# A change to a kernel

A Trainium2 kernel in raw Bass. Each change is traced through the code before it is run; then its result is given, and at the end why.

## The inputs

From the reference program:

~~~python
kernel_name = 'mk_xattn_ffn_d1_seqx_r4_91c804'
~~~

The reference program's inputs, by name, type and shape:

~~~text
x: float32 [4, 1024, 256]
ctx_1024: float32 [4, 77, 256]
mask_SxS2_ik0: int32 [1024, 77]
L0_xattn_Wq: float32 [256, 256]
L0_xattn_bq: float32 [256]
L0_xattn_Wk: float32 [256, 256]
L0_xattn_bk: float32 [256]
L0_xattn_Wv: float32 [256, 256]
L0_xattn_bv: float32 [256]
L0_xattn_Wo: float32 [256, 256]
L0_xattn_bo: float32 [256]
L0_ffn_gate_weight: float32 [32, 256]
L0_ffn_e_score_correction_bias: float32 [32]
L0_ffn_experts_gate_up: float32 [32, 256, 256]
L0_ffn_experts_down: float32 [32, 256, 128]
L0_ffn_shared_gate_w: float32 [256, 256]
L0_ffn_shared_up_w: float32 [256, 256]
L0_ffn_shared_down_w: float32 [256, 256]
~~~

## The kernel

This version passes the check below. Parts that the changes do not touch are left out, as marked.

~~~python
import concourse.bass as bass
from concourse import mybir
from contextlib import ExitStack
import itertools
import numpy as np
B, S, D = 4, 1024, 256
C, H, DH = 77, 16, 16
E, I, TOPK = 32, 128, 6
NG, GS, TOPG = 8, 4, 4
SI = 256
P = 128
KT = D // P
NT = B * S // P
SB = S // P
ROUTE_SCALE = 2.5
EPS = 1e-5
HC = H * C
NCH = -(-HC // P)
PV = DH + 1
HCOLS = 4 * C
MASKED = -float(2 ** 60)
REGION = B * S + P
SHARE = B * S // P
TAKEN, FIRST_TAKEN = -3.0e38, 3.0e38
ROWS = P + E * REGION
NTB = -(-((B * S * TOPK + E * (P - 1)) // P) // 16) * 16
RX = 12
RY = 8
YP = RY // 2
PARTS = (0, 4, 16, NT)
RG = 10
ADD0 = 24
OUT0 = ADD0 + 3
NPR = NTB // 2
UA, UB = 4, 8
WORK = 13056
PACED = NT - 3
OFFS = (2, 4, 6)
LATE = [t for t in range(NT) if t >= NT - B or t % ((NT - B) // B) in OFFS]
EARLY = [t for t in range(NT) if t not in LATE]
NPL = len(LATE) // 2
U0 = NT + 4 - NPL // 2
NX = len(LATE)
def chunk_head(c):
    return min(P * c // C, H - 3)
CONST = {}
def _const_layout():
    at = 0
    for name, n in (("ident", P), ("submask", 2), ("vmask", NCH * 3), ("half_neg", E), ("ones", P),
                    ("iota", E), ("regcol", 2), ("third", 3), ("tri", P), ("rep", HCOLS),
                    ("shares", E), ("step", 2 * NT + 2)):
        CONST[name] = (at, at + n)
        at += n
    return at
NCONST = _const_layout()
NFIRST = CONST["iota"][0]
def constants():
    c = np.zeros((P, NCONST + NTB), np.float32)
    def put(name, a):
        lo, hi = CONST[name]
        c[:, lo:hi] = a
    p = np.arange(P)[:, None]
    put("ident", np.eye(P))
    put("submask", (p % 32) // DH == np.arange(2)[None])
    vm = np.zeros((P, NCH, 3))
    for ch in range(NCH):
        row = ch * P + np.arange(P)
        for j in range(3):
            vm[:, ch, j] = (row // C == chunk_head(ch) + j) & (row < HC)
    put("vmask", vm.reshape(P, -1))
    put("iota", np.arange(E)[None])
    put("regcol", np.concatenate([P + REGION * p, E * (P + REGION * p) + p - (E - 1)], 1))
    c[:, NCONST:] = np.arange(NTB)[None] + 1
    put("third", p == np.arange(3)[None])
    put("half_neg", -0.5)
    put("tri", p < np.arange(P)[None])
    put("ones", 1.0)
    put("rep", p == np.arange(HCOLS)[None] % C)
    put("shares", np.where(p < (REGION - P * SHARE) // SHARE, 2 * SHARE, SHARE) * np.arange(E)[None]
# ... lines 80 to 86 left out
def build(nc, x, mask, wq, wk, wv, wo, bqk, bvo, ctx_t, gate_w, gate_b, egu, edn, sgu, sdn, const_in, ids_in, out):
    fp32, bf16, i32, u32 = mybir.dt.float32, mybir.dt.bfloat16, mybir.dt.int32, mybir.dt.uint32
    ALU, ACT, AX = mybir.AluOpType, mybir.ActivationFunctionType, mybir.AxisListType
    rows = nc.dram_tensor("rows", (ROWS, D), fp32, kind="Internal").ap()
    yrows = nc.dram_tensor("yrows", (NTB * P, D), fp32, kind="Internal").ap()
    tabd = nc.dram_tensor("tabd", (5, E, NT), fp32, kind="Internal").ap()
    with ExitStack() as ctx:
        def sb(name, shape, dt=fp32):
            return ctx.enter_context(nc.sbuf_tensor(name, shape, dt))
        S_ = {}
        def sem(name):
            S_[name] = ctx.enter_context(nc.semaphore(name))
            return S_[name]
# ... lines 100 to 164 left out
        bo_p = wgu[:, S:S + 3 * P]
        x1w = wdn[:, (E - NX) * D:]
        at = 0
        for shape in ([P, 2, D],) * 6 + ([P, 2, NCH * P], [P, NCH, P], [P, 4, D], [P, KT, D], [P, KT, D], [P, KT, E],
# ... lines 169 to 181 left out
        def late_pair(p):
            t0, t1 = LATE[2 * p:2 * p + 2]
            return store.rearrange("p (t d) -> p t d", t=NT)[:, t0:t1 + 1:t1 - t0, :]
        def x1_pair(p):
            t = LATE[2 * p]
            if t >= NT - B:
                return vbf[:, t - (NT - B):t - (NT - B) + 2, 0:D]
            return x1w[:, (B + 2 * p) * D:(B + 2 * p + 2) * D].rearrange("p (b d) -> p b d", b=2)
        def late_ps(p, part):
            return sc_ps[:, 2 * (1 - p % 2) + part, :]
# ... lines 192 to 223 left out
        bank = [ctx.enter_context(nc.psum_tensor(f"bank{i}", [P, 512], fp32)) for i in range(4, 8)]
        sc_ps = ctx.enter_context(nc.psum_tensor("sc_ps", [P, 4, 512], fp32))
# ... lines 226 to 240 left out
        VB = (4, 6, 7, 4, 6)
# ... lines 242 to 260 left out
        def need(eng, name, t, per=1):
            eng.wait_ge(S_[name], (t + 1) * per)
        def freed(eng, name, t, ring, per=1):
            if isinstance(t, int) and t < ring:
                return
            eng.wait_ge(S_[name], (t - (ring - 1)) * per)
        def stored(eng, m, s):
            if s:
                eng.wait_ge(scat[m], s * 16 * TOPK)
# ... lines 270 to 275 left out
        def const(name):
            lo, hi = CONST[name]
            return cst[:, lo:hi]
        block = ctx.enter_context(nc.Block())
        LEAD, LAG = 1, 6
        def over_tiles(step):
            for n in range(-LEAD, NT + LAG):
                def tile(lag, n=n):
                    t = n - lag
                    return (t, t % UA, t // B) if 0 <= t < NT else None
                step(tile, n)
        def at_tile(tile, lag, stage):
            got = tile(lag)
            if got is not None:
                stage(*got)
        def over_pairs(step):
            for n in range(-1, NPR + 2):
                def tile(lag, n=n):
                    i = n - lag
                    return (i, i % UB, i // UB) if 0 <= i < NPR else None
# ... lines 296 to 301 left out
        def stored_before(t):
            return min(NTB, ((t + 1) * P * TOPK + E * (P - 1)) // P)
        @block.sync
        def _(sp):
# ... lines 306 to 311 left out
                             x[:, s * P:(s + 1) * P, :].rearrange("b p d -> p b d")).then_inc(ld_x[s], 16)
                if s == 0:
                    sp.dma_start(cst[:, NFIRST:NCONST], const_in[:, NFIRST:NCONST]).then_inc(S_["ld_mask"], 16)
                    sp.dma_start(maskw[0:C, :], mask).then_inc(S_["ld_mask"], 16)
            sp.dma_start(jrow, const_in[:, NCONST:NCONST + NTB]).then_inc(S_["ld_s"], 16)
            need(sp, "pad_ready", 0)
            sp.dma_start(wsgu[:, :, :], sgu.rearrange("(k p) n -> p k n", p=P)).then_inc(S_["ld_s"], 16)
            sp.dma_start(wsdn[:, :, :], sdn.rearrange("(k p) n -> p k n", p=P)).then_inc(S_["ld_s"], 16)
            def ld_down(e0):
                sp.dma_start(wdn[:, e0 * D:(e0 + 4) * D].rearrange("p (e n) -> p e n", e=4),
                             edn[e0:e0 + 4].rearrange("e p n -> p e n")).then_inc(S_["ld_edn"], 16)
            def ld_experts(t, m, s):
                need(sp, "x1", t)
                if t == 0:
                    need(sp, "wg_free", 0)
                if t < E // 2:
                    e0 = 2 * t
                    sp.dma_start(wgu[:, e0 * 512:(e0 + 2) * 512].rearrange("p (e k n) -> p e k n", e=2, k=KT),
                                 egu[e0:e0 + 2].rearrange("e (k p) n -> p e k n", p=P)).then_inc(S_["ld_egu"], 16)
                elif t < E // 2 + (E - NX) // 4:
                    if t == E // 2:
                        sp.wait_ge(S_["kbd_ready"], 2)
                        need(sp, "vbd_ready", 0, B + NCH)
                        sp.wait_ge(S_["bo_parts"], 9)
                    ld_down(4 * t - 2 * E)
            ahead = rows[0:E * REGION, :].rearrange("(e r) d -> r e d", r=REGION)
            def st_pads(t, m, s):
                if t >= NT - E // 4:
                    e0 = 4 * (t - NT + E // 4)
                    sp.dma_start(ahead[0:P, e0:e0 + 4, :],
                                 padrow[:, :].unsqueeze(1).broadcast_to([P, 4, D])).then_inc(pads_st, 16)
            def step(tile, n):
                at_tile(tile, 0, ld_experts)
                at_tile(tile, 0, st_pads)
            over_tiles(step)
            need(sp, "sbase", len(EARLY) - 1)
            ld_down(E - NX)
            for i in range(1, NX // 4):
                sp.wait_ge(S_["base"], 2 * i)
                ld_down(E - NX + 4 * i)
            need(sp, "tab", 0)
            sp.dma_start(tabd.rearrange("q e t -> e q t"),
                         tab[0:E, NT:6 * NT].rearrange("e (q t) -> e q t", q=5)).then_inc(S_["tab_st"], 16)
            need(sp, "tab_st", 0, 16)
            sp.dma_start(pc[:, :, :], tabd[0:2].rearrange("q e t -> q (e t)").rearrange("q (p c) -> p q c", p=P)
                         ).then_inc(S_["tab_ld"], 16)
            sp.wait_ge(S_["table"], 2)
            sp.wait_ge(pads_st, 16 * E // 4)
            for one in scat:
                sp.wait_ge(one, 16 * TOPK * NT // 4)
            sp.wait_ge(S_["gap"], TOPK * PACED)
            starts = {}
            def ld_tile(j):
                if j % UB == 0:
                    for i, r in enumerate(load_table(mybir.EngineType.SP, 2, j, UB, ROWS - P)):
                        starts[j + i] = r
                if j >= RX:
                    need(sp, "xeT_ps", (j - RX) // 2)
                sp.dma_start(xe[:, j % RX, :], rows[bass.ds(starts.pop(j), P), :]).then_inc(ld_xe[j % RX], 16)
            def st_rows(j):
                need(sp, "ye", j // 2)
                if j >= RY:
                    sp.wait_ge(y_st[j % RY], 16 * (j // RY))
                sp.dma_start(yrows[j * P:(j + 1) * P, :],
                             ye[:, (j // 2) % YP, (j % 2) * D:(j % 2 + 1) * D]).then_inc(y_st[j % RY], 16)
            def st_out(t):
                need(sp, "part", t, TOPK)
                b, s = t % B, t // B
                sp.dma_start(out[b, s * P:(s + 1) * P, :], outb[:, t % 3, :]).then_inc(out_sts[t % 3], 16)
            def ld_bc(q, to):
                sp.dma_start(to.rearrange("p e t -> p (e t)"), tabd[q:q + 1].rearrange("q e t -> q (e t)").broadcast_to([P, E * NT])
                             ).then_inc(S_["bc_ld"], 16)
            for j in range(RX):
                ld_tile(j)
            need(sp, "base", NPL - 1)
            ld_bc(2, bcA)
            ld_bc(4, bcB)
            for n in range(OUT0 + NT * TOPK // 2):
                if n == 3:
                    need(sp, "yaddr", 1)
                    ld_bc(3, bcB)
                if n < NPR:
                    for j in (2 * n, 2 * n + 1):
                        st_rows(j)
                    for j in (2 * n + RX, 2 * n + RX + 1):
                        if j < NTB:
                            ld_tile(j)
                t, part = divmod(n - OUT0, TOPK // 2)
                if part == TOPK // 2 - 1 and t >= 0:
                    st_out(t)
            for i in range(3):
                sp.wait_ge(out_sts[i], 16 * len(range(i, NT, 3)))
        @block.gpsimd
        def _(pool):
            pool.memset(padrow[:, :], 0.0).then_inc(S_["pad_ready"], 1)
            pool.memset(probs[:, :, HC:NCH * P], 0.0).then_inc(S_["probs_zero"], 1)
            pool.memset(selcum[:, :], 0.0).then_inc(S_["selcum"], 1)
            pool.memset(gmax[:, NG:], FIRST_TAKEN).then_inc(S_["top_ends"], 1)
            pool.memset(masked[:, E:], FIRST_TAKEN).then_inc(S_["top_ends"], 1)
            need(pool, "ld_const", 0, 16)
            def inverse_part(i):
                mine = slice(PARTS[i], PARTS[i + 1])
                need(pool, "var1_ready", i)
                pool.tensor_tensor(rstd1[:, mine], tmp1[:, 0, mine], const("half_neg")[:, 0:PARTS[i + 1] - PARTS[i]],
                                   ALU.pow).then_inc(S_["rstd1_ready"], 1)
            inverse_part(0)
            inverse_part(1)
            def late_inverse(t, m, s):
                if t == 1:
                    inverse_part(2)
            gaps = itertools.count()
            def gap(dead):
                done = next(gaps)
                if done:
                    pool.wait_ge(S_["gap"], done)
                pool.memset(dead, 0.0).then_inc(S_["gap"], 1)
# ... lines 428 to 447 left out
            def step(tile, n):
                at_tile(tile, 0, inverse_std(NT - 1, NT))
                at_tile(tile, 3, scatter(0))
                at_tile(tile, 0, inverse_std(NT - 2, NT - 1))
                at_tile(tile, 3, scatter(1))
                at_tile(tile, 0, inverse_std(0, NT - 2))
                at_tile(tile, 0, late_inverse)
            over_tiles(step)
            def gather(t):
                n = stored_before(t)
                need(pool, "dest2", t)
                for k in range(TOPK):
# ... lines 460 to 470 left out
                    pool.indirect_dma_start(yg[:, g % RG, :], None, yrows[0:n * P, :],
                                            bass.IndirectOffsetOnAxis(ap=dest[:, t, k:k + 1], axis=0)
                                            ).then_inc(ld_y[g % RG], 16)
            need(pool, "base", NPL - 1)
            for t in range(NT):
                gather(t)
        @block.scalar
        def _(a):
# ... lines 479 to 488 left out
            def ev_v(pair):
                def stage(t, m, s):
                    if t == 0:
                        need(a, "v_ps", 2 * pair + 1)
                        a.activation(vrows[0:C, 2 * pair:2 * pair + 2, :].rearrange("p b d -> p (b d)"),
                                     bank[2 + pair][0:C, :], ACT.Copy).then_inc(S_["vrows"], 1)
                return stage
# ... lines 496 to 501 left out
            def ev_xT(t, m, s):
                need(a, "xT_ps", t)
                freed(a, "q_ps", t, 2)
                a.activation(xnT[:, m % 2, :].rearrange("p (k n) -> p k n", k=KT), xT_ps, ACT.Copy).then_inc(S_["xnT"], 1)
            def ev_q(t, m, s):
                need(a, "q_ps", t)
                freed(a, "scores", t, 2)
                for h in range(2):
                    last = a.activation(qT[:, m % 2, h * P:(h + 1) * P], q_ps[:, h * P:(h + 1) * P], ACT.Identity,
                                        bias=bias_qk[:, h:h + 1])
                last.then_inc(S_["qT"], 1)
            def exps(t, m, s):
                need(a, "score_sub", t)
                a.activation(probs[:, m % 2, 0:HC], probs[:, m % 2, 0:HC], ACT.Exp,
                             scale=float(DH) ** -0.5).then_inc(S_["probs"], 1)
            def ev_pT(f):
                def stage(t, m, s):
                    need(a, f"pT_ps{f}", t)
                    if t >= 1:
                        a.wait_ge(S_["pv"], 3 * (t - 1) + f + 1)
                    n = min(4, NCH - 4 * f)
                    a.activation(pTf[:, 4 * f * P:(4 * f + n) * P], pT_ps[f][:, 0:n * P], ACT.Copy).then_inc(S_[f"pT{f}"], 1)
                return stage
            def ev_oT(t, m, s):
                need(a, "oT_ps", t)
                freed(a, "y_ps", t, 2)
                a.activation(oT[:, m % 2, :], oT_ps, ACT.Copy).then_inc(S_["oT"], 1)
            def ev_x2T(t, m, s):
                need(a, "x2T_ps", t)
                a.activation(store[:, t * D:(t + 1) * D].rearrange("p (k n) -> p k n", k=KT), x2T_ps,
                             ACT.Copy).then_inc(S_["xn2T"], 1)
            def half_tanh(t, m, s):
                if t in EARLY:
                    need(a, "up_ps", EARLY.index(t))
                    a.activation(store[:, t * D:(t + 1) * D], gate_ps, ACT.Tanh, scale=0.5).then_inc(S_["th"], 1)
            def gate_exp(t, m, s):
                need(a, "logits", t)
                freed(a, "gate_add", t, 2)
                a.activation(gexp[:, m % 2, :], lg_ps, ACT.Exp, scale=-1.0).then_inc(S_["gate_exp"], 1)
            def late_tanh(p):
                need(a, "lup_ps", p)
                a.activation(late_pair(p), late_ps(p, 0).rearrange("p (b d) -> p b d", b=2), ACT.Tanh, scale=0.5).then_inc(S_["lth"], 1)
            def late_even(n):
                if U0 <= n < U0 + NPL // 2:
                    late_tanh(2 * (n - U0))
            def late_odd(n):
                if U0 < n <= U0 + NPL // 2:
                    late_tanh(2 * (n - U0) - 1)
            def step(tile, n):
                at_tile(tile, 2, ev_pT(1))
                at_tile(tile, 1, exps)
                at_tile(tile, 0, ev_q)
                at_tile(tile, 4, ev_x2T)
                at_tile(tile, 5, half_tanh)
                late_odd(n)
                at_tile(tile, -1, norm1)
                at_tile(tile, 1, ev_pT(2))
                at_tile(tile, 4, gate_exp)
                at_tile(tile, -1, ev_xT)
                at_tile(tile, -1, ev_v(0))
                at_tile(tile, -1, ev_v(1))
                at_tile(tile, 2, ev_oT)
                at_tile(tile, 1, ev_pT(0))
                late_even(n)
            over_tiles(step)
            for one in scat:
                a.wait_ge(one, 16 * TOPK * NT // 4)
            a.wait_ge(S_["ld_egu"], 16 * (E // 2))
            a.wait_ge(S_["table"], 2)
            def ev_xeT(i, m, q):
                need(a, "xeT_ps", i)
                freed(a, "gu_ps", i, 2)
                a.activation(xeT[:, m % 2, :], ps8[m % 2], ACT.Copy).then_inc(S_["xeT"], 1)
            def silu(i, m, q):
                need(a, "gu_ps", i)
                freed(a, "hid", i, 2)
                a.activation(act[:, m % 2, :].rearrange("p (w n) -> p w n", w=2),
                             ps8[2 + m % 2].rearrange("p (w n) -> p w n", w=2)[:, :, 0:I], ACT.Silu).then_inc(S_["act"], 1)
            named = {}
            def lay_weights(i, m, q):
                if m == 0:
                    for w, e in enumerate(load_table(mybir.EngineType.Activation, 0, 2 * i, 2 * UB, E - 1)):
                        if w % 2 == 1:
                            named[2 * i + w] = e
                freed(a, "gu_ps", i, 2)
                if i == 0:
                    need(a, "base", NPL - 1)
                a.activation(wst[1][m % 2], wgu[:, bass.ds(named.pop(2 * i + 1) * 512, 512)], ACT.Copy).then_inc(S_["laid1"], 1)
            def ev_ye(i, m, q):
                need(a, "ye_ps", i)
                if i == 0:
                    need(a, "base", NPL - 1)
                if i >= YP:
                    for w in range(2):
                        a.wait_ge(y_st[(2 * i + w) % RY], 16 * ((2 * i + w) // RY))
                a.activation(ye[:, i % YP, :], ps8[6 + m % 2], ACT.Copy).then_inc(S_["ye"], 1)
            def pstep(tile, n):
                at_tile(tile, -1, ev_xeT)
                at_tile(tile, -1, lay_weights)
                at_tile(tile, 0, silu)
                at_tile(tile, 1, ev_ye)
            over_pairs(pstep)
        @block.tensor
        def _(pe):
# ... lines 606 to 623 left out
            def v_last(t, m, s):
                if t == 0:
                    v_row(3)
            def v_chunks(c0, c1):
                def stage(t, m, s):
                    if t:
                        return
                    if c0 == 0:
                        need(pe, "vrows", 0, 2)
                    for c in range(c0, c1):
                        off, n0 = c * P % C, chunk_head(c) * DH
                        if c >= 6:
                            pe.wait_ge(S_["vbd_ready"], B + c // 2 * 2 - 4)
                        mm(vchunk[c].rearrange("p (b n) -> p b n", b=B), const("rep")[0:C, off:off + P],
                           vrows[0:C, :, n0:n0 + 3 * DH], start=True, stop=True).then_inc(S_["vchunk_ps"], 1)
                return stage
# ... lines 640 to 679 left out
            def tr_p(f):
                def stage(t, m, s):
                    if f == 0:
                        read_out(pe, "o", t, -1)
                    if f == 1:
                        read_out(pe, "gate_exp", t, -3)
                        if 1 <= t <= 2:
                            read_out(pe, "pT1", t, -1)
                    if f == 2:
                        need(pe, "probs", t)
                        if t == 0:
                            need(pe, "probs_zero", 0)
                            pe.wait_ge(S_["vbd_ready"], B + NCH)
                        read_out(pe, "x1", t, -2)
                        if 1 <= t <= 1:
                            read_out(pe, "pT2", t, -1)
                    for c in range(4 * f, min(4 * f + 4, NCH)):
                        last = nc.tensor.transpose(pT_ps[f][:, (c % 4) * P:(c % 4 + 1) * P],
                                                   probs[:, m % 2, c * P:(c + 1) * P], ident)
                    last.then_inc(S_[f"pT_ps{f}"], 1)
                return stage
            def pv(f):
                def stage(t, m, s):
                    need(pe, f"pT{f}", t)
                    if f == 0:
                        read_out(pe, "pT0", t, 0)
                    for c in range(4 * f, min(4 * f + 4, NCH)):
                        n0 = chunk_head(c) * PV
                        last = mm(pv_ps[:, n0:n0 + 3 * PV], pT[:, c, :], vbd[:, m, c, :, :].rearrange("p a b -> p (a b)"),
                                  start=c == 0, stop=c == NCH - 1, skip_group_check=True)
                    last.then_inc(S_["pv"], 1)
                return stage
# ... lines 712 to 764 left out
                last.then_inc(S_["up_ps"], 1)
            def dn(t, m, s):
                if t not in EARLY:
                    return
                need(pe, "hidt", EARLY.index(t), 2)
                need(pe, "score_sub0", t + 5)
                for k in range(KT):
                    last = mm(dn_ps, store[:, t * D + k * P:t * D + (k + 1) * P], wsdn[:, k, :], start=k == 0,
                              stop=k == KT - 1)
                last.then_inc(S_["dn_ps"], 1)
            def late_up(p):
                xs = late_pair(p).rearrange("p b (k n) -> p b k n", k=KT)
                if p == 0:
                    need(pe, "score_sub", NT - 1)
                elif p == 1:
                    need(pe, "hidt", len(EARLY) - 1, 2)
                    need(pe, "sbase", len(EARLY) - 1)
                else:
                    need(pe, "lhid", p - 2, 2)
                for part in (1, 0):
                    if part == 0 and p >= 2:
                        need(pe, "base", p - 2)
                    for h in range(2):
                        for k in range(KT):
                            last = mm(late_ps(p, part).rearrange("p (b h n) -> p b h n", b=2, h=KT)[:, :, h, :],
                                      wsgu[:, k, part * SI + h * P:part * SI + (h + 1) * P],
                                      xs[:, :, k, :], start=k == 0, stop=k == KT - 1)
                last.then_inc(S_["lup_ps"], 1)
            def late_down(p):
                need(pe, "lhid", p, 2)
                for b in range(2):
                    t = LATE[2 * p + b]
                    for k in range(KT):
                        last = mm(late_ps(p, 0)[:, b * D:(b + 1) * D],
                                  store[:, t * D + k * P:t * D + (k + 1) * P], wsdn[:, k, :],
                                  start=k == 0, stop=k == KT - 1)
                last.then_inc(S_["ldn"], 1)
            def late_a(n):
                if U0 <= n < U0 + NPL // 2:
                    late_up(2 * (n - U0))
            def late_b(n):
                if U0 < n < U0 + NPL // 2:
                    late_down(2 * (n - U0) - 1)
            def late_c(n):
                if U0 <= n < U0 + NPL // 2:
                    late_up(2 * (n - U0) + 1)
                    late_down(2 * (n - U0))
            def count_chosen(t0, t1):
                for t in range(t0, t1):
                    last = mm(cum_ps, sel[:, t, :], stepb[:, NT - t:2 * NT + 1 - t], start=t == 0, stop=t == NT - 1)
                if t1 == NT:
                    last.then_inc(S_["cum_ps"], 1)
            def count_early(t, m, s):
                if t == NT - 1:
                    count_chosen(0, NT - 2)
            def count_last(t, m, s):
                if t == NT - 1:
                    count_chosen(NT - 2, NT)
            def step(tile, n):
                at_tile(tile, 4, gate)
                at_tile(tile, 0, qk)
                at_tile(tile, -1, tr_x)
                at_tile(tile, -1, v_last)
                at_tile(tile, 0, v_chunks(0, 6))
                at_tile(tile, 2, tr_o)
                at_tile(tile, 1, tr_p(0))
                at_tile(tile, 1, tr_p(1))
                at_tile(tile, -1, q_proj)
                late_a(n)
                at_tile(tile, 2, o_proj)
                at_tile(tile, 3, tr_x2)
                at_tile(tile, 0, v_chunks(6, NCH))
                at_tile(tile, 4, up)
                at_tile(tile, 5, dn)
                at_tile(tile, 4, count_early)
                at_tile(tile, 1, pv(0))
                at_tile(tile, 1, pv(1))
                at_tile(tile, 1, pv(2))
                late_b(n)
                at_tile(tile, 4, rank)
                at_tile(tile, 4, count_last)
                late_c(n)
                at_tile(tile, 0, tr_p(2))
            over_tiles(step)
            def number_blocks():
                need(pe, "fresh", 0)
                mm(pos_ps, const("tri")[0:E, 0:E], fresh[0:E, :], start=True, stop=False)
                mm(pos_ps, const("ones")[0:E, 0:E], begun[0:E, 0:NT], start=False,
                   stop=True).then_inc(S_["pos_ps"], 1)
            def lay_table():
                for c in range(E * NT // P):
                    need(pe, "named", c)
                    last = mm(sch_ps, const("ones")[:, 0:1], oh[:, c, :], start=c == 0, stop=c == E * NT // P - 1)
                last.then_inc(S_["sch_ps"], 1)
            number_blocks()
            late_down(NPL - 1)
            lay_table()
            pe.wait_ge(S_["table"], 2)
            need(pe, "base", NPL - 1)
            def tr_xe(i, m, q):
                for w in range(2):
                    j = 2 * i + w
                    pe.wait_ge(ld_xe[j % RX], (j // RX + 1) * 16)
                    for k in range(KT):
                        last = nc.tensor.transpose(ps8[m % 2][:, (2 * w + k) * P:(2 * w + k + 1) * P],
                                                   xe[:, j % RX, k * P:(k + 1) * P], ident)
                last.then_inc(S_["xeT_ps"], 1)
            expert = {}
            def gate_up(i, m, q):
                if m == 0:
                    for w, e in enumerate(load_table(mybir.EngineType.PE, 0, 2 * i, 2 * UB, E - 1)):
                        expert[2 * i + w] = e
                need(pe, "xeT", i)
                freed(pe, "hid", i, 2)
                for w in range(2):
                    need(pe, f"laid{w}", i)
                    for g in range(2):
                        for k in range(KT):
                            last = mm(ps8[2 + m % 2][:, (2 * w + g) * P:(2 * w + g + 1) * P],
                                      wst[w][m % 2][:, k * 2 * I + g * I:k * 2 * I + (g + 1) * I],
                                      xeT[:, m % 2, (2 * w + k) * P:(2 * w + k + 1) * P], start=k == 0, stop=k == KT - 1)
                last.then_inc(S_["gu_ps"], 1)
            def down(i, m, q):
                need(pe, "hid", i)
                freed(pe, "ye", i, 2)
                if i == 0:
                    pe.wait_ge(S_["ld_edn"], 16 * (E // 4))
                for w in range(2):
                    e = expert.pop(2 * i + w)
                    last = mm(ps8[6 + m % 2][:, w * D:(w + 1) * D], hid[:, m % 2, w * P:(w + 1) * P],
                              wdn[:, bass.ds(e * D, D)], start=True, stop=True)
                last.then_inc(S_["ye_ps"], 1)
            def pstep(tile, n):
                at_tile(tile, -1, tr_xe)
                at_tile(tile, 0, gate_up)
                at_tile(tile, 1, down)
            over_pairs(pstep)
        @block.vector
        def _(v):
# ... lines 904 to 1002 left out
            def four(half):
                return sc_ps[:, 2 * half:2 * half + 2, 0:HCOLS].rearrange("p r (h c) -> p r h c", h=4)
            def row_max(half):
                def stage(t, m, s):
                    need(v, "scores", t)
                    red(mx4[:, 2 * half:2 * half + 2, :], four(half), AX.X, ALU.max).then_inc(S_[f"score_max{half}"], 1)
                return stage
            def shift(half):
                def stage(t, m, s):
                    need(v, f"score_max{half}", t)
                    if half == 0:
                        freed(v, "pT_ps1", t, 2)
                    last = tt(probs[:, m % 2, 0:HC].rearrange("p (r h c) -> p r h c", r=4, h=4)[:, 2 * half:2 * half + 2],
                              four(half), mx4[:, 2 * half:2 * half + 2, :].unsqueeze(3).broadcast_to([P, 2, 4, C]),
                              ALU.subtract)
                    last.then_inc(S_[("score_sub0", "score_sub")[half]], 1)
                return stage
            pvv = pv_ps.rearrange("p (h n) -> p h n", h=H)
            def inverse_sums(t, m, s):
                need(v, "pv", t, 3)
                v.reciprocal(rsum[:, :], pvv[:, :, DH]).then_inc(S_["o_rcp"], 1)
# ... lines 1024 to 1033 left out
            def x1_stats(t, m, s):
                need(v, "x1", t)
                v.bn_stats(stats2[:, :], x1_at(t)).then_inc(S_["stats2"], 1)
            def x1_mean_var(t, m, s):
                need(v, "stats2", t)
                v.bn_aggr(mv2[:, m % 2, :], stats2[:, :]).then_inc(S_["mv2"], 1)
# ... lines 1040 to 1049 left out
            def gate_add(t, m, s):
                need(v, "gate_exp", t)
                ts(gsum[:, :], gexp[:, m % 2, :], 1.0, None, ALU.add).then_inc(S_["gate_add"], 1)
            def sigmoid(t, m, s):
                need(v, "gate_add", t)
                v.reciprocal(score[:, m % 2, :], gsum[:, :]).then_inc(S_["score"], 1)
            def corrected(t, m, s):
                need(v, "score", t)
                tt(sfc[:, :], score[:, m % 2, :], gbias[:, :], ALU.add).then_inc(S_["sfc"], 1)
            def group_max(t, m, s):
                need(v, "sfc", t)
                red(gmax[:, 0:NG], sfc[:, :].rearrange("p (g n) -> p g n", g=NG), AX.X, ALU.max).then_inc(S_["group"], 1)
            def group_top(t, m, s):
                v.wait_ge(S_["group"], 3 * t + 1)
                v.max(gtop[:, :], gmax[:, :]).then_inc(S_["group"], 1)
            def group_take(t, m, s):
                v.wait_ge(S_["group"], 3 * t + 2)
                v.match_replace(gleft[:, :], gtop[:, :], gmax[:, :], TAKEN).then_inc(S_["group"], 1)
# ... lines 1068 to 1073 left out
            def expert_top(t, m, s):
                v.wait_ge(S_["expert"], 3 * t + 1)
                v.max(etop[:, :], masked[:, :]).then_inc(S_["expert"], 1)
            def expert_take(t, m, s):
                v.wait_ge(S_["expert"], 3 * t + 2)
                v.match_replace(eleft[:, :], etop[:, :], masked[:, :], TAKEN).then_inc(S_["expert"], 1)
            def expert_select(t, m, s):
                v.wait_ge(S_["expert"], 3 * t + 3)
                ts(sel[:, t, :], eleft[:, 0:E], TAKEN, None, ALU.is_equal).then_inc(S_["sel"], 1)
            def chosen_scores(t, m, s):
                v.wait_ge(S_["expert"], 3 * t + 3)
                v.scalar_tensor_tensor(wsel[:, t, :], eleft[:, 0:E], TAKEN, score[:, m % 2, :], ALU.is_equal, ALU.mult)
            def gated(i):
                def stage(t, m, s):
                    if t not in EARLY:
                        return
                    mine = store[:, t * D:(t + 1) * D]
                    if i == 0:
                        need(v, "th", EARLY.index(t))
                        v.scalar_tensor_tensor(mine, mine, 1.0, gate_ps, ALU.add, ALU.mult).then_inc(S_["hidt"], 1)
                    else:
                        v.wait_ge(S_["hidt"], 2 * EARLY.index(t) + 1)
                        v.scalar_tensor_tensor(mine, mine, 0.5, up_ps, ALU.mult, ALU.mult).then_inc(S_["hidt"], 1)
                return stage
            def add_shared(t, m, s):
                if t in EARLY:
                    need(v, "dn_ps", EARLY.index(t))
                    tt(store[:, t * D:(t + 1) * D], dn_ps, x1_at(t), ALU.add).then_inc(S_["sbase"], 1)
            def place_chosen(t, m, s):
                need(v, "rank", t)
                tt(place[:, :, t], rk_ps, sel[:, t, :], ALU.mult).then_inc(S_["place"], 1)
            def count_on(t, m, s):
                need(v, "rank", t)
                tt(selcum[:, :], selcum[:, :], sel[:, t, :], ALU.add).then_inc(S_["selcum"], 1)
            def place_index(t, m, s):
                need(v, "place", t)
                v.max(dest[:, t, :], place[:, :, t]).then_inc(S_["dest"], 1)
            def late_hidden(p):
                need(v, "lth", p)
                v.scalar_tensor_tensor(late_pair(p), late_pair(p), 1.0, late_ps(p, 0).rearrange("p (b d) -> p b d", b=2), ALU.add, ALU.mult).then_inc(S_["lhid"], 1)
                v.wait_ge(S_["lhid"], 2 * p + 1)
                v.scalar_tensor_tensor(late_pair(p), late_pair(p), 0.5, late_ps(p, 1).rearrange("p (b d) -> p b d", b=2), ALU.mult, ALU.mult).then_inc(S_["lhid"], 1)
            def late_base(p):
                need(v, "ldn", p)
                tt(late_pair(p), late_ps(p, 0).rearrange("p (b d) -> p b d", b=2), x1_pair(p), ALU.add).then_inc(S_["base"], 1)
            def late_middle(n):
                if U0 < n < U0 + NPL // 2:
                    late_base(2 * (n - U0 - 1))
                    late_hidden(2 * (n - U0) - 1)
            def late_end(n):
                if U0 < n < U0 + NPL // 2:
                    late_base(2 * (n - U0) - 1)
                if U0 <= n < U0 + NPL // 2:
                    late_hidden(2 * (n - U0))
            def step(tile, n):
                at_tile(tile, 5, expert_take)
                at_tile(tile, 6, count_on)
                at_tile(tile, 1, row_max(1))
                at_tile(tile, 1, shift(1))
                at_tile(tile, 1, late_values)
                at_tile(tile, 1, late_bias)
                at_tile(tile, 1, late_stats)
                at_tile(tile, 5, expert_select)
                at_tile(tile, 3, residual)
                at_tile(tile, 3, x1_stats)
                at_tile(tile, 5, chosen_scores)
                at_tile(tile, 5, gated(0))
                at_tile(tile, 6, add_shared)
                at_tile(tile, 5, gated(1))
                at_tile(tile, 5, place_chosen)
                at_tile(tile, 2, inverse_sums)
                at_tile(tile, 2, normalise)
                at_tile(tile, 3, x1_mean_var)
                at_tile(tile, 4, gate_add)
                at_tile(tile, 3, x1_var_eps)
                at_tile(tile, 5, place_index)
                late_middle(n)
                at_tile(tile, 4, sigmoid)
                at_tile(tile, 3, norm2)
                at_tile(tile, 4, corrected)
                at_tile(tile, 0, row_max(0))
                at_tile(tile, 4, group_max)
                at_tile(tile, 0, shift(0))
                at_tile(tile, 4, group_top)
                at_tile(tile, 4, group_take)
                at_tile(tile, 4, mask_groups)
                at_tile(tile, 4, expert_top)
                late_end(n)
            over_tiles(step)
            v.memset(tab[0:E, 0:NT], 0.0).then_inc(S_["sch"], 1)
            v.memset(run[0:E, :, 0:NT], 0.0).then_inc(S_["sch"], 1)
            pos1, row, code, a_old, a_new = (tab[0:E, (1 + i) * NT:(2 + i) * NT] for i in range(5))
            back, lack, differ = moved[0:E, 0:NT + 1], moved[0:E, NT + 1:NT + 2], moved[0:E, NT + 2:2 * NT + 2]
            total = begun[0:E, NT:NT + 1]
            begun_int = begun_i[0:E, :].bitcast(i32)
            def begin_blocks():
                need(v, "cum_ps", 0)
                ts(begun_int, cum_ps, float(P - 1), None, ALU.add).then_inc(S_["sch"], 1)
                v.wait_ge(S_["sch"], 3)
                ts(begun_int, begun_int, 7, None, ALU.logical_shift_right).then_inc(S_["sch"], 1)
                v.wait_ge(S_["sch"], 4)
                v.tensor_copy(begun[0:E, :], begun_int).then_inc(S_["sch"], 1)
                v.wait_ge(S_["sch"], 5)
                v.scalar_tensor_tensor(lack, total, float(P), cum_ps[:, NT:NT + 1], ALU.mult,
                                       ALU.subtract).then_inc(S_["sch"], 1)
                tt(fresh[0:E, :], begun[0:E, 1:NT + 1], begun[0:E, 0:NT], ALU.subtract).then_inc(S_["fresh"], 1)
                ts(thr[0:E, :], begun[0:E, 0:NT], float(P), const("regcol")[0:E, 0:1], ALU.mult,
                   ALU.add).then_inc(S_["sch"], 1)
                ts(code, begun[0:E, 0:NT], float(P * E), const("regcol")[0:E, 1:2], ALU.mult,
                   ALU.add).then_inc(S_["sch"], 1)
                v.wait_ge(S_["sch"], 8)
                ts(back, begun[0:E, :], total, lack, ALU.is_equal, ALU.mult).then_inc(S_["sch"], 1)
                v.wait_ge(S_["sch"], 9)
                v.scalar_tensor_tensor(row, back[:, 1:NT + 1], -float(E), code, ALU.mult, ALU.add).then_inc(S_["sch"], 1)
                tt(thr[0:E, :], thr[0:E, :], back[:, 0:NT], ALU.subtract).then_inc(S_["sch"], 1)
                v.scalar_tensor_tensor(differ, back[:, 1:NT + 1], -float(P), back[:, 0:NT], ALU.add,
                                       ALU.subtract).then_inc(S_["sch"], 1)
            def follow_blocks():
                need(v, "pos_ps", 0)
                v.scalar_tensor_tensor(pos1, pos_ps, 1.0, fresh[0:E, :], ALU.add, ALU.mult).then_inc(S_["sch"], 1)
                before = tab[0:E, 0:2 * NT]
                for i in range(5):
                    v.wait_ge(S_["sch"], i + 13)
                    after = run[0:E, i % 2, :]
                    tt(after[:, NT:2 * NT], before[:, NT:2 * NT], before[:, NT - 2 ** i:2 * NT - 2 ** i],
                       ALU.max).then_inc(S_["sch"], 1)
                    before = after
                last = before[:, NT - 1:2 * NT - 1]
                v.wait_ge(S_["sch"], 18)
                v.scalar_tensor_tensor(a_old, last, float(P), thr[0:E, :], ALU.mult, ALU.subtract).then_inc(S_["sch"], 1)
                tt(apart[0:E, :], pos1, last, ALU.subtract).then_inc(S_["sch"], 1)
                v.wait_ge(S_["sch"], 20)
                v.scalar_tensor_tensor(a_new, apart[0:E, :], float(P), differ, ALU.mult, ALU.add).then_inc(S_["tab"], 1)
            def name_blocks():
                need(v, "tab_ld", 0, 16)
                v.wait_ge(S_["ld_s"], 48)
                for c in range(E * NT // P):
                    ts(oh[:, c, :], jrow, pc[:, 0, c:c + 1], pc[:, 1, c:c + 1], ALU.is_equal,
                       ALU.mult).then_inc(S_["named"], 1)
            def read_table():
                need(v, "sch_ps", 0)
                ts(codes[:, 0:NTB], sch_ps, float(E - 1), None, ALU.add).then_inc(S_["sch"], 1)
                v.wait_ge(S_["sch"], 21)
                ts(table[:, 0:NTB], codes[:, 0:NTB], E - 1, None, ALU.bitwise_and).then_inc(S_["table"], 1)
                ts(table[:, 2 * P:2 * P + NTB], codes[:, 0:NTB], 5, None, ALU.logical_shift_right).then_inc(S_["table"], 1)
            def address_rows(i):
                if i == 0:
                    v.wait_ge(S_["bc_ld"], 32)
                    v.scalar_tensor_tensor(bcA, place[:, :, :], float(E), bcA, ALU.mult, ALU.is_ge).then_inc(S_["yaddr"], 1)
                    return
                need(v, "yaddr", i - 1)
                if i == 1:
                    tt(bcA, bcA, bcB, ALU.mult).then_inc(S_["yaddr"], 1)
                if i == 2:
                    v.wait_ge(S_["bc_ld"], 48)
                    tt(bcA, bcA, bcB, ALU.add).then_inc(S_["yaddr"], 1)
                if i == 3:
                    tt(bcA, bcA, place[:, :, :], ALU.add).then_inc(S_["yaddr"], 1)
                if i == 4:
                    v.scalar_tensor_tensor(place[:, :, :], place[:, :, :], 0.0, bcA, ALU.is_gt,
                                           ALU.mult).then_inc(S_["yaddr"], 1)
            def address_slots(t0, t1):
                if t0 == 0:
                    need(v, "yaddr", 0, 5)
                    for one in scat:
                        v.wait_ge(one, 16 * TOPK * NT // 4)
                for t in range(t0, t1):
                    v.max(dest[:, t, :], place[:, :, t]).then_inc(S_["dest2"], 1)
            begin_blocks()
            late_base(NPL - 2)
            late_hidden(NPL - 1)
            follow_blocks()
            late_base(NPL - 1)
            red(wnorm[:, 0, :], wsel[:, :, :], AX.X, ALU.add).then_inc(S_["wnorm"], 1)
            v.wait_ge(S_["wnorm"], 1)
            ts(wnorm[:, 1, :], wnorm[:, 0, :], 1e-20, None, ALU.add).then_inc(S_["wnorm"], 1)
            v.wait_ge(S_["wnorm"], 2)
            v.reciprocal(wnorm[:, 2, :], wnorm[:, 1, :]).then_inc(S_["wnorm"], 1)
            v.wait_ge(S_["wnorm"], 3)
            ts(wnorm[:, 0, :], wnorm[:, 2, :], ROUTE_SCALE, None, ALU.mult).then_inc(S_["wnorm"], 1)
            v.wait_ge(S_["wnorm"], 4)
            name_blocks()
            read_table()
            v.wait_ge(S_["table"], 2)
            v.wait_ge(S_["ld_egu"], 16 * (E // 2))
            def hidden(i, m, q):
                need(v, "act", i)
                freed(v, "ye_ps", i, 2)
                tt(hid[:, m % 2, :].rearrange("p (w n) -> p w n", w=2), act[:, m % 2, :].rearrange("p (w n) -> p w n", w=2),
                   ps8[2 + m % 2].rearrange("p (w n) -> p w n", w=2)[:, :, I:2 * I], ALU.mult).then_inc(S_["hid"], 1)
            def slot_weights(t):
                freed(v, "slotw", t, 1, 3)
                tt(eqk[:, :, :], place[:, :, t].unsqueeze(1).broadcast_to([P, TOPK, E]),
                   dest[:, t, 0:TOPK].unsqueeze(2).broadcast_to([P, TOPK, E]), ALU.is_equal).then_inc(S_["slotw"], 1)
                v.wait_ge(S_["slotw"], 3 * t + 1)
                v.scalar_tensor_tensor(eqk[:, :, :], eqk[:, :, :], wnorm[:, 0, t:t + 1],
                                       wsel[:, t, :].unsqueeze(1).broadcast_to([P, TOPK, E]), ALU.mult,
                                       ALU.mult).then_inc(S_["slotw"], 1)
                v.wait_ge(S_["slotw"], 3 * t + 2)
                if t >= 2:
                    need(v, "part", t - 2, TOPK)
                red(slotw[:, t % 2, 0:TOPK], eqk[:, :, :], AX.X, ALU.add).then_inc(S_["slotw"], 1)
            def add_rows(t, k):
                g = t * TOPK + k
                if k == 0:
                    v.wait_ge(S_["slotw"], 3 * t + 3)
                    if t >= 3:
                        v.wait_ge(out_sts[t % 3], 16 * (t // 3))
                else:
                    v.wait_ge(S_["part"], g)
                v.wait_ge(ld_y[g % RG], 16 * (g // RG + 1))
                so_far = store[:, t * D:(t + 1) * D] if k == 0 else outb[:, t % 3, :]
                v.scalar_tensor_tensor(outb[:, t % 3, :], yg[:, g % RG, :], slotw[:, t % 2, k:k + 1], so_far, ALU.mult,
                                       ALU.add).then_inc(S_["part"], 1)
            def combine(n):
                for g in (2 * (n - ADD0), 2 * (n - ADD0) + 1):
                    t, k = divmod(g, TOPK)
                    if 0 <= t < NT:
                        if k == 0:
                            slot_weights(t)
# ... lines 1294 to 1302 left out
            ADDRESS = (1, 2, 6, 7, 8)
# ... lines 1304 to 1318 left out
def kernel(x, ctx_1024, mask_SxS2_ik0, L0_xattn_Wq, L0_xattn_bq, L0_xattn_Wk, L0_xattn_bk, L0_xattn_Wv, L0_xattn_bv,
# ... lines 1320 to 1341 left out
    aps = [nc.dram_tensor(n, a.shape, mybir.dt.from_np(a.dtype), kind="ExternalInput").ap() for n, a in arrays.items()]
    out = nc.dram_tensor("out", (B, S, D), mybir.dt.float32, kind="ExternalOutput").ap()
# ... lines 1344 to 1346 left out
~~~

## The check

Each version is built for the chip and then run in the instruction-level simulator with its race detector on. The run must end, and the outputs must be finite and agree with the reference within bounds. A version can fail by a data race, a semaphore race, a deadlock, NaN or inf, wrong values, a read of memory that it has not written, or a refusal by the build. The simulator fills memory that was never written with NaN and refuses most reads of bytes that still belong to an earlier tile. The race detector takes semaphore waits and drains, with what follows from them, as order. Queue order serves between TensorE's matmuls and transposes, except in the row-tile case below; on another engine it does not order a compute instruction's write after an earlier compute instruction's read, whatever the distance. It also counts as data races, when nothing orders them, two engines on one PSUM bank and 32-partition quadrant, reads included; two matmuls from different row tiles of one tiling mode into one bank and quadrant; and two Pool instructions in which different Q7 cores both read or both write the same 16 partitions, the cores being counted from each operand's start partition. A wait on an engine's compute instruction covers its earlier compute instructions. Most reads of SBUF or PSUM bytes last written under another tensor's name are refused, padding included.

## Change 1, to the kernel above

~~~diff
--- before.py
+++ after.py
@@ -39,7 +39,8 @@
 LATE = [t for t in range(NT) if t >= NT - B or t % ((NT - B) // B) in OFFS]
 EARLY = [t for t in range(NT) if t not in LATE]
 NPL = len(LATE) // 2
-U0 = NT + 4 - NPL // 2
+LOOPED = 4
+U0 = NT + 4 - LOOPED
 NX = len(LATE)
 def chunk_head(c):
     return min(P * c // C, H - 3)
@@ -346,15 +347,17 @@
             over_tiles(step)
             need(sp, "sbase", len(EARLY) - 1)
             ld_down(E - NX)
-            for i in range(1, NX // 4):
+            def ld_behind(i):
                 sp.wait_ge(S_["base"], 2 * i)
                 ld_down(E - NX + 4 * i)
+            ld_behind(1)
             need(sp, "tab", 0)
             sp.dma_start(tabd.rearrange("q e t -> e q t"),
                          tab[0:E, NT:6 * NT].rearrange("e (q t) -> e q t", q=5)).then_inc(S_["tab_st"], 16)
             need(sp, "tab_st", 0, 16)
             sp.dma_start(pc[:, :, :], tabd[0:2].rearrange("q e t -> q (e t)").rearrange("q (p c) -> p q c", p=P)
                          ).then_inc(S_["tab_ld"], 16)
+            ld_behind(2)
             sp.wait_ge(S_["table"], 2)
             sp.wait_ge(pads_st, 16 * E // 4)
             for one in scat:
@@ -383,6 +386,7 @@
                              ).then_inc(S_["bc_ld"], 16)
             for j in range(RX):
                 ld_tile(j)
+            ld_behind(3)
             need(sp, "base", NPL - 1)
             ld_bc(2, bcA)
             ld_bc(4, bcB)
@@ -541,19 +545,16 @@
             def late_tanh(p):
                 need(a, "lup_ps", p)
                 a.activation(late_pair(p), late_ps(p, 0).rearrange("p (b d) -> p b d", b=2), ACT.Tanh, scale=0.5).then_inc(S_["lth"], 1)
-            def late_even(n):
-                if U0 <= n < U0 + NPL // 2:
-                    late_tanh(2 * (n - U0))
-            def late_odd(n):
-                if U0 < n <= U0 + NPL // 2:
-                    late_tanh(2 * (n - U0) - 1)
+            def late_act(n):
+                if U0 < n <= U0 + LOOPED:
+                    late_tanh(n - 1 - U0)
             def step(tile, n):
                 at_tile(tile, 2, ev_pT(1))
                 at_tile(tile, 1, exps)
                 at_tile(tile, 0, ev_q)
                 at_tile(tile, 4, ev_x2T)
                 at_tile(tile, 5, half_tanh)
-                late_odd(n)
+                late_act(n)
                 at_tile(tile, -1, norm1)
                 at_tile(tile, 1, ev_pT(2))
                 at_tile(tile, 4, gate_exp)
@@ -562,8 +563,9 @@
                 at_tile(tile, -1, ev_v(1))
                 at_tile(tile, 2, ev_oT)
                 at_tile(tile, 1, ev_pT(0))
-                late_even(n)
             over_tiles(step)
+            for p in range(LOOPED, NPL):
+                late_tanh(p)
             for one in scat:
                 a.wait_ge(one, 16 * TOPK * NT // 4)
             a.wait_ge(S_["ld_egu"], 16 * (E // 2))
@@ -799,16 +801,12 @@
                                   store[:, t * D + k * P:t * D + (k + 1) * P], wsdn[:, k, :],
                                   start=k == 0, stop=k == KT - 1)
                 last.then_inc(S_["ldn"], 1)
-            def late_a(n):
-                if U0 <= n < U0 + NPL // 2:
-                    late_up(2 * (n - U0))
-            def late_b(n):
-                if U0 < n < U0 + NPL // 2:
-                    late_down(2 * (n - U0) - 1)
-            def late_c(n):
-                if U0 <= n < U0 + NPL // 2:
-                    late_up(2 * (n - U0) + 1)
-                    late_down(2 * (n - U0))
+            def late_pe(n):
+                p = n - U0
+                if 0 <= p < LOOPED:
+                    late_up(p)
+                    if p:
+                        late_down(p - 1)
             def count_chosen(t0, t1):
                 for t in range(t0, t1):
                     last = mm(cum_ps, sel[:, t, :], stepb[:, NT - t:2 * NT + 1 - t], start=t == 0, stop=t == NT - 1)
@@ -830,7 +828,6 @@
                 at_tile(tile, 1, tr_p(0))
                 at_tile(tile, 1, tr_p(1))
                 at_tile(tile, -1, q_proj)
-                late_a(n)
                 at_tile(tile, 2, o_proj)
                 at_tile(tile, 3, tr_x2)
                 at_tile(tile, 0, v_chunks(6, NCH))
@@ -840,10 +837,9 @@
                 at_tile(tile, 1, pv(0))
                 at_tile(tile, 1, pv(1))
                 at_tile(tile, 1, pv(2))
-                late_b(n)
                 at_tile(tile, 4, rank)
                 at_tile(tile, 4, count_last)
-                late_c(n)
+                late_pe(n)
                 at_tile(tile, 0, tr_p(2))
             over_tiles(step)
             def number_blocks():
@@ -856,9 +852,14 @@
                     need(pe, "named", c)
                     last = mm(sch_ps, const("ones")[:, 0:1], oh[:, c, :], start=c == 0, stop=c == E * NT // P - 1)
                 last.then_inc(S_["sch_ps"], 1)
-            number_blocks()
-            late_down(NPL - 1)
-            lay_table()
+            for p in range(LOOPED, NPL + 1):
+                if p == LOOPED + 1:
+                    number_blocks()
+                if p == NPL - 1:
+                    lay_table()
+                if p < NPL:
+                    late_up(p)
+                late_down(p - 1)
             pe.wait_ge(S_["table"], 2)
             need(pe, "base", NPL - 1)
             def tr_xe(i, m, q):
@@ -1116,24 +1117,21 @@
             def late_base(p):
                 need(v, "ldn", p)
                 tt(late_pair(p), late_ps(p, 0).rearrange("p (b d) -> p b d", b=2), x1_pair(p), ALU.add).then_inc(S_["base"], 1)
-            def late_middle(n):
-                if U0 < n < U0 + NPL // 2:
-                    late_base(2 * (n - U0 - 1))
-                    late_hidden(2 * (n - U0) - 1)
-            def late_end(n):
-                if U0 < n < U0 + NPL // 2:
-                    late_base(2 * (n - U0) - 1)
-                if U0 <= n < U0 + NPL // 2:
-                    late_hidden(2 * (n - U0))
+            def late_dve(n):
+                p = n - 1 - U0
+                if 0 <= p < LOOPED - 1:
+                    if p:
+                        late_base(p - 1)
+                    late_hidden(p)
             def step(tile, n):
                 at_tile(tile, 5, expert_take)
                 at_tile(tile, 6, count_on)
+                at_tile(tile, 5, expert_select)
                 at_tile(tile, 1, row_max(1))
                 at_tile(tile, 1, shift(1))
                 at_tile(tile, 1, late_values)
                 at_tile(tile, 1, late_bias)
                 at_tile(tile, 1, late_stats)
-                at_tile(tile, 5, expert_select)
                 at_tile(tile, 3, residual)
                 at_tile(tile, 3, x1_stats)
                 at_tile(tile, 5, chosen_scores)
@@ -1147,7 +1145,7 @@
                 at_tile(tile, 4, gate_add)
                 at_tile(tile, 3, x1_var_eps)
                 at_tile(tile, 5, place_index)
-                late_middle(n)
+                late_dve(n)
                 at_tile(tile, 4, sigmoid)
                 at_tile(tile, 3, norm2)
                 at_tile(tile, 4, corrected)
@@ -1158,7 +1156,6 @@
                 at_tile(tile, 4, group_take)
                 at_tile(tile, 4, mask_groups)
                 at_tile(tile, 4, expert_top)
-                late_end(n)
             over_tiles(step)
             v.memset(tab[0:E, 0:NT], 0.0).then_inc(S_["sch"], 1)
             v.memset(run[0:E, :, 0:NT], 0.0).then_inc(S_["sch"], 1)
@@ -1240,9 +1237,18 @@
                 for t in range(t0, t1):
                     v.max(dest[:, t, :], place[:, :, t]).then_inc(S_["dest2"], 1)
             begin_blocks()
+            late_base(LOOPED - 2)
+            late_hidden(LOOPED - 1)
+            follow_blocks()
+            for p in range(LOOPED, NPL - 2):
+                late_base(p - 1)
+                late_hidden(p)
+            name_blocks()
+            late_base(NPL - 3)
+            late_hidden(NPL - 2)
+            read_table()
             late_base(NPL - 2)
             late_hidden(NPL - 1)
-            follow_blocks()
             late_base(NPL - 1)
             red(wnorm[:, 0, :], wsel[:, :, :], AX.X, ALU.add).then_inc(S_["wnorm"], 1)
             v.wait_ge(S_["wnorm"], 1)
@@ -1252,8 +1258,6 @@
             v.wait_ge(S_["wnorm"], 3)
             ts(wnorm[:, 0, :], wnorm[:, 2, :], ROUTE_SCALE, None, ALU.mult).then_inc(S_["wnorm"], 1)
             v.wait_ge(S_["wnorm"], 4)
-            name_blocks()
-            read_table()
             v.wait_ge(S_["table"], 2)
             v.wait_ge(S_["ld_egu"], 16 * (E // 2))
             def hidden(i, m, q):
~~~

### Trace

1. The diff, in order.
   - `LOOPED = 4`, `U0 = NT + 4 - LOOPED`.
   - sync: the `ld_down` loop behind `base` becomes `ld_behind(1)`, `(2)`, `(3)`, the last two moved past the `pc` load and past the first `xe` loads.
   - scalar: one `late_tanh` per trip, the rest after the loop.
   - tensor: one `late_up`/`late_down` step per trip, the rest woven around `number_blocks` and `lay_table`.
   - vector: one `late_base`/`late_hidden` step per trip. `expert_select` moves ahead of `row_max(1)`. After the loop the pairs sit around `follow_blocks`, `name_blocks` and `read_table`, and `wnorm` comes after `read_table`.
   - No new buffer, shape or semaphore.

2. Numbers. NT=32, and LATE = 2,4,6,9,11,13,16,18,20,23,25,27,28..31, so NX=16 and NPL=8. Old U0 = 36-4 = 32; new U0 = 32. The loop runs n=-1..37. NTB = 224. `late_ps(p, part)`: even p uses sc banks 2,3; odd p uses banks 0,1.

3. Coverage.
   - PE n=32: up0. n=33: up1, down0. n=34: up2, down1. n=35: up3, down2. After: up4, down3; number; up5, down4; up6, down5; lay_table; up7, down6; down7.
   - ACT n=33..36: tanh 0..3, then 4..7.
   - DVE n=33: hid0. n=34: base0, hid1. n=35: base1, hid2. After: begin; base2, hid3; follow; base3, hid4; base4, hid5; name; base5, hid6; read; base6, hid7; base7.
   - Every pair occurs once and in order, so totals are lup 8, lth 8, lhid 16, ldn 8, base 8.

4. Does the loop part deadlock?
   - PE n=32 up0 waits score_sub ≥32, given by `shift(1)` at DVE n=32.
   - up1 at n=33 waits for all of `hidt` and `sbase`. The last EARLY tile is 26, with `gated` at n=31 and `add_shared` at n=32.
   - ACT n=33 tanh0 needs up0. DVE n=33 hid0 needs tanh0. PE n=33 down0 needs lhid 2. DVE n=34 base0 needs ldn 1 and hid1 needs up1.
   - PE n=34 up2 needs lhid 2 and base 1; down1 needs lhid 4. DVE n=35 base1 needs ldn 2 and hid2 needs up2. PE n=35 up3 needs lhid 4 and base 2; down2 needs lhid 6.
   - Each wait points to something already reachable.

5. Cross-waits in those trips. `late_pe` follows `rank` on PE. The body of `rank` is left out; if it waits for tile n-4's `sel`, that is DVE trip n+1, near the start. For `rank(30)` at PE n=34, DVE must finish n=34, whose hid1 needs up1 and tanh1, both behind PE n=33. On ACT n=34, tanh1 precedes `gate_exp(30)` but needs only lup 2 from PE n=33, behind `rank(29)`, whose `sel` belongs to the start of DVE n=34. DVE n=33 needs `gate_exp(29)`, behind tanh0, behind `rank(28)`. `norm2(31)` sits after `late_dve(34)`, which needs PE n=33 only. The chain descends and has no cycle.

6. After the loop.
   - `begin_blocks` needs `cum_ps`, made by `count_last` at PE n=35, before `late_pe(35)`.
   - up4: lhid 6, base 3; base2 precedes `follow_blocks`. down3: lhid 8, hid3, also before follow.
   - `number_blocks` needs only `fresh`. Follow then runs; base3 and hid4 need ldn 4 and lup 5, available.
   - up5: lhid 8, base 4, from base3. down4: lhid 10, hid4. Base4 and hid5 follow.
   - up6: lhid 10, base 5. down5: lhid 12.
   - `name_blocks` needs `tab_ld`. SP reached that after `ld_behind(1)`, which waits base 2, reached at n=35.
   - `lay_table` needs 8 `named`. Base5 and hid6 need ldn 6 and lup 7, both earlier on PE than `lay_table`. `read_table` needs `sch_ps`.
   - up7: lhid 12, base 6 (base5). down6: lhid 14. Base6 and hid7 follow, then down7 at lhid 16 and base7. Nothing blocks.

7. PSUM banks. up(p) writes part 1 only after lhid 2(p-1), the last read of that bank by pair p-2, and part 0 only after base p-1 under `need(pe, "base", p - 2)`. down(p) overwrites part 0 after both `late_hidden` reads, and these follow the tanh through `lth`. For these accesses, the quadrant collision that the Trainium skill describes under PSUM would need two engines in one bank; these waits separate them. Could `pos_ps`, `sch_ps`, `rk_ps` or `cum_ps` lie in sc_ps? The old order ran up0 before `rank(28)` and up7 before `number_blocks`, each with full 512-column results, so an overlap with `rk_ps` or `pos_ps` is unlikely; for `sch_ps` that order shows nothing. `number_blocks` still waits `fresh`, after the `lack` read of `cum_ps`; `lay_table` waits `named`, after the `pos_ps` read.

8. Does moving `expert_select` lose cover? Its input `eleft` is guarded by its own wait `3*t+3`. Next trip's `expert_take` waits for `expert_top`, issued after both readers. The `sel` increment no longer covers `row_max(1)`, `shift(1)` and the three `late_*` stages. The first two read only sc_ps, whose next PE writer is guarded elsewhere by score semaphores in partly unseen lines. `late_values` and its siblings are left out.

9. Store data. up7 reads tiles 30 and 31 of `store`; the late tanh overwrites a pair only after its `lup`, and the PE gate reads precede that on PE's queue.

10. `wdn`. x1w starts at expert 16; pair p<6 uses slots 4+2p and 5+2p. `ld_behind(i)` writes slots 4i..4i+3, pairs 2i-2 and 2i-1, so base ≥ 2i is exact: 2, 4, 6. Pairs 6 and 7 live in `vbf`. Total `ld_edn` is 4+1+3 = 8 loads, 128, the value `down` awaits. `ld_behind(2)` needs base3, after follow, and SP has already issued `pc` by then. `ld_behind(3)` precedes `ld_bc` and depends on nothing SP issues later.

11. `table` used to imply base 8; now it fires before base6. Who relied on it? PE has `need(pe, "base", NPL - 1)` before `tr_xe`; ACT has it before `lay_weights`, and `ev_xeT` follows PE; pool has it before gathers; SP has it before `ld_bc`. Only the `xe` ring is loaded on `table` alone. Whether `xe`, `oh` or `codes` overlay `vbf` or `wsel` depends on the carve, which is left out. The separate base waits beside `table` in the passing code show the late pairs treated as independent of `table`.

12. Counters. `sch` values 13..21 involve no late instruction. `wnorm` keeps its own chain 1..4 and is finished before `slot_weights` reads it. Each semaphore keeps its incrementing engines.

13. Weighing. Deadlock closes by steps 4 to 6, banks likely by step 7, `wdn` by step 10. The riskiest new access is the load of `xe` and the write of `oh` before base7. The later waits on `base` close everything printed except the unseen overlay. The forecast is a pass, with a data race over overlaid bytes as the remaining chance.

Verdict before the run: it passes the check (chance of passing: 79 in 100).

### Result

The version passed the check.

## Why change 1 passed

A near version deadlocked:

~~~text
DeadlockException: Deadlock detected!
simulate(): machine quiescent with 41 timeline(s) still parked — deadlock:
  Core 0: DVE waits for SP, SP waits for DVE.
  Core 0: DVE is stuck at I-17736 (EventSemaphore, just before kernel.py:1205): tab_ld (Sem177) is 0 and must be >= 1
~~~

From that version to this one:

~~~diff
--- before.py
+++ after.py
@@ -348,7 +348,8 @@
             need(sp, "sbase", len(EARLY) - 1)
             ld_down(E - NX)
-            for i in range(1, NX // 4):
+            def ld_behind(i):
                 sp.wait_ge(S_["base"], 2 * i)
                 ld_down(E - NX + 4 * i)
+            ld_behind(1)
             need(sp, "tab", 0)
             sp.dma_start(tabd.rearrange("q e t -> e q t"),
@@ -357,4 +358,5 @@
             sp.dma_start(pc[:, :, :], tabd[0:2].rearrange("q e t -> q (e t)").rearrange("q (p c) -> p q c", p=P)
                          ).then_inc(S_["tab_ld"], 16)
+            ld_behind(2)
             sp.wait_ge(S_["table"], 2)
             sp.wait_ge(pads_st, 16 * E // 4)
@@ -385,4 +387,5 @@
             for j in range(RX):
                 ld_tile(j)
+            ld_behind(3)
             need(sp, "base", NPL - 1)
             ld_bc(2, bcA)
~~~

The place most easily broken is the sync queue. It must start the `tabd` store and, after that, the `pc` load, which raises `tab_ld`, while `name_blocks` on the Vector queue waits with `need(v, "tab_ld", 0, 16)`. At that wait the vector has issued only `late_base` 0 to 4: two in the loop, one before `follow_blocks`, two in `for p in range(LOOPED, NPL - 2)`. So `base` can reach at most 5. `late_base(NPL - 3)` stands after `name_blocks()`.

The near version ran `for i in range(1, NX // 4)` ahead of `need(sp, "tab", 0)`. Its last trip, i = 3, waits for `base` 6 and cannot pass. The message shows this cycle: DVE waits for SP, SP waits for DVE, and `tab_ld` is 0. The message prints "must be >= 1" where the code waits for 16; likely it counts in other units.

Here only `ld_behind(1)` (`base` 2, reached in the loop) precedes the load. `ld_behind(2)` needs 4, and `ld_behind(3)`, needing 6, comes after the `table` wait. The sixth increment comes before `read_table()`, so it depends on nothing that sync issues later. The same waits still hold each `wdn` load until the pairs whose `x1w` bytes it overwrites are summed. The deciding rule, in-order queues with blocking waits, is read from the code and the message.

The trace in hindsight. The forecast was right. Step 6 decided it: `tab_ld` needs only `ld_behind(1)`, base 2. Step 10 closed the later loads, but never set the third load's base 6 against the 5 reachable at `name_blocks`, the edge that broke the near version.

Step 8 is false in "The first two read only sc_ps": `shift(1)` also reads `mx4`, after its own wait on `score_max1`.

Steps 5, 8 and 11 rested partly on left-out lines: `rank`, the `late_*` stages and the carve. Step 11 inferred independence from where the passing code waits. The pass settles for the checker the doubts about a `rank` cycle, the moved `expert_select` and overlays with `xe` or `oh`; on a chip they are not run.

To carry over. When work on one queue is spread around a wait for another queue's DMA, count the increments issued before that wait, and compare them with every threshold the DMA's queue must pass before issuing it.
